# A change to a kernel

A Trainium2 kernel in raw Bass. Each change is traced through the code before it is run; then its result is given, and at the end why.

## The inputs

From the reference program:

~~~python
kernel_name = 'mk_adj_ffn_d1_adj_r2_0c1cb7'
~~~

The reference program's inputs, by name, type and shape:

~~~text
x: float32 [8192, 128]
adj: float32 [8192, 8192]
L0_gnn_W: float32 [128, 128]
L0_ffn_W_fx: float32 [512, 128]
L0_ffn_b_fx: float32 [512]
L0_ffn_W_x: float32 [512, 128]
L0_ffn_b_x: float32 [512]
L0_ffn_W_slice: float32 [64, 64]
L0_ffn_b_slice: float32 [64]
L0_ffn_temperature: float32 [1, 8, 1, 1]
L0_ffn_hy_in_w: float32 [1168, 512]
L0_ffn_hy_conv_w: float32 [640, 3]
L0_ffn_hy_conv_b: float32 [640]
L0_ffn_hy_dt_bias: float32 [8]
L0_ffn_hy_A_log: float32 [8]
L0_ffn_hy_D: float32 [8]
L0_ffn_hy_fcD_w: float32 [8, 512]
L0_ffn_hy_norm_w: float32 [512]
L0_ffn_hy_out_w: float32 [512, 512]
L0_ffn_out_w: float32 [128, 512]
L0_ffn_out_b: float32 [128]
~~~

## The kernel

This version passes the check below. Parts that the changes do not touch are left out, as marked.

~~~python
from collections import namedtuple
from contextlib import ExitStack, contextmanager
import concourse.bass as bass
from concourse import mybir
ALU = mybir.AluOpType
ACT = mybir.ActivationFunctionType
AX = mybir.AxisListType
F32 = mybir.dt.float32
F32R = mybir.dt.float32r
P = 128
D = 128
CH = 512
T4 = CH // P
RING = 4
H = 8
HD = 64
G = 64
HG = H * G
INNER = H * HD
NS = 64
CONV = INNER + 2 * NS
KW = 3
PROJ = 2 * INNER + 2 * NS + 2 * H
LN_EPS = 1e-5
EXP_MAX = 88.0
DECAY_MIN = -1.0e4
Chunk = namedtuple("Chunk", "n m J first")
Seg = namedtuple("Seg", "rounds chunks")
class Steps:
    def __init__(self, sem, names):
        self.sem, self.names = sem, names.split()
    def value(self, name, rnd=0):
        return rnd * len(self.names) + self.names.index(name) + 1
def wait_step(eng, steps, name, rnd=0):
    eng.wait_ge(steps.sem, steps.value(name, rnd))
@contextmanager
def rounds(eng, count):
    if count == 1:
        yield 0
    else:
        with eng.Fori(0, count) as g:
            yield g
def plan_first_reading(blocks):
    plan, n, m = [], 0, 0
    for K in range(blocks):
        a, b = divmod(K, RING)
        sums, both = [], []
        straight = [Chunk(n + i, None, RING * a + b + 1 + i, False) for i in range(RING - 1 - b)]
        n += len(straight)
        if straight:
            sums.append(Seg(1, straight))
        loops = blocks // RING - 1 - a
        if loops:
            sums.append(Seg(loops, [Chunk(n + i, None, RING * (a + 1) + i, False) for i in range(RING)]))
            n += RING * loops
        done = 0
        for k in (1, a - 1) if a else ():
            if k:
                both.append(Seg(k, [Chunk(n + i, m + i, RING * done + i, done == 0 and i == 0) for i in range(RING)]))
                n, m, done = n + RING * k, m + RING * k, done + k
        both.append(Seg(1, [Chunk(n + i, m + i, RING * a + i, a == 0 and i == 0) for i in range(b + 1)]))
        n += b + 1
        m += b + 1
        plan.append((sums, both))
    return plan, n, m
def plan_second_reading(blocks, n, m):
    plan = []
    for I in reversed(range(blocks - 1)):
        a, b = divmod(I, RING)
        segs = []
        straight = RING - 1 - b
        if straight:
            segs.append(Seg(1, [Chunk(n + i, m + i, I + 1 + i, i == 0) for i in range(straight)]))
            n, m = n + straight, m + straight
        loops = blocks // RING - 1 - a
        parts = [loops] if straight else [1, loops - 1]
        if not I:
            parts = [loops - 1, 1]
        done = 0
        for k in parts:
            if k:
                segs.append(Seg(k, [Chunk(n + i, m + i, RING * (a + 1 + done) + i, not segs and i == 0)
                                    for i in range(RING)]))
                n, m, done = n + RING * k, m + RING * k, done + k
        plan.append((I, segs))
    return plan, n, m
def gnn_slice_ffn(nc, x, adj, gnn_W, W_fx, b_fx, W_x, b_x, W_slice, b_slice, temperature, in_w, conv_w,
                  conv_b, dt_bias, A_log, Dp, fcD_w, norm_w, hy_out_w, out_w, out_b, out):
    N = x.shape[0]
    BL = N // CH
    TILES = N // P
    first_plan, n1, m1 = plan_first_reading(BL)
    second_plan, n2, m2 = plan_second_reading(BL, n1, m1)
    assert n1 == BL * BL and n1 % RING == 0 and n2 % RING == 0 and m2 % 2 == 0
    SLICE_LAST = TILES + 4
    M0 = m1
    N0 = n1
    def sliced(m_base):
        i = m_base - M0
        k = i // 2
        return k if i > 0 and i % 2 == 1 and k <= TILES - 7 else None
    with ExitStack() as ctx:
        def sb(name, shape, dt=F32):
            return ctx.enter_context(nc.sbuf_tensor(name, shape, dt))
        def psum(name, shape):
            return ctx.enter_context(nc.psum_tensor(name, shape, F32))
        def sem(name):
            return ctx.enter_context(nc.semaphore(name))
# ... lines 109 to 112 left out
        bank_c = psum("bank_c", [P, CH])
# ... lines 114 to 120 left out
        s_lo = sb("s_lo", [P, 2, CH], F32R)
# ... lines 122 to 129 left out
        w_raw = sw
# ... lines 131 to 142 left out
        part = sb("part", [P, T4, BL])
# ... lines 144 to 169 left out
        sw_dram = nc.dram_tensor("sw_dram", [N, HG], F32, kind="Internal").ap()
        a_in = [sem(f"a_in{i}") for i in range(RING)]
        act_sum = sem("act_sum")
        dve_sum = sem("dve_sum")
        t_done = sem("t_done")
        hi_done = sem("hi_done")
        lo_done = sem("lo_done")
        sh_done = sem("sh_done")
        sl_done = sem("sl_done")
        mm_done = sem("mm_done")
# ... lines 180 to 185 left out
        w_landed = [sem(f"w_landed{i}") for i in range(2)]
# ... lines 187 to 212 left out
        units = [("in", in_w[r * P:min((r + 1) * P, PROJ), :], min(P, PROJ - r * P),
                  in_wT[:, :, r * P:min((r + 1) * P, PROJ)]) for r in range(-(-PROJ // P))]
        units += [("ho", hy_out_w[r * P:(r + 1) * P, :], P, hy_outT[:, :, r * P:(r + 1) * P])
                  for r in range(INNER // P)]
        units += [("fx", W_fx.rearrange("(t p) d -> p t d", p=P), P, W_fxT[:, :].rearrange("p (t d) -> p t d", t=T4))]
        units += [("ow", out_w[:, :], P, out_wT[:, :, :])]
        units += [("fd", fcD_w[:, :], H, fcD_T[:, :, :])]
        PER = 2
        unit_block = {u: u // PER for u in range(len(units))}
        c_uses = ["g", ("x", 0)]
        for K in range(BL):
            if K + 1 < BL:
                c_uses.append(("x", K + 1))
            c_uses += [("w", u) for u in unit_block if unit_block[u] == K]
        def c_use(u):
            return c_uses.index(u)
        w_sl = lnx[0:G, 0, 0:HD]
# ... lines 230 to 234 left out
        regions = [[ap, 0, size] for ap, size in (
            (supf, TILES * D), (logit[:, :, :].rearrange("p a g -> p (a g)"), 2 * HG),
            (expd[:, :, :].rearrange("p a g -> p (a g)"), 2 * HG))]
        def tmp(parts, *shape):
            size = 1
            for k in shape:
                size *= k
            region = next(r for r in regions if r[1] + size <= r[2])
            ap = region[0][0:parts, region[1]:region[1] + size]
            region[1] += size
            if len(shape) == 2:
                ap = ap.rearrange("p (a b) -> p a b", b=shape[1])
            return ap
        L = G
        KC = INNER // P
# ... lines 250 to 263 left out
        CK = KC + 2
# ... lines 265 to 307 left out
        MIX_V = Steps(sem("mix_v"), "snorm snorm_e rsnorm st_b st_s u uTc gpad C0 C1 xpad bpad c0 c1 c2 cb "
# ... lines 309 to 311 left out
        MIX_A = Steps(sem("mix_a"), "TT u_z cexp zexp dexp dln aexp dneg dec0 dec1 sqrt mhi")
        MIX_T = Steps(sem("mix_t"), "snorm st uT z xbc bc dt cb xtok seg0 seg1 fcd y ygT ot M")
        MIX_P = Steps(sem("mix_p"), "bdz")
# ... lines 315 to 320 left out
        def lin(base, step, g):
            return base + step * g
# ... lines 323 to 326 left out
        LAST_BLOCKS = [(r, n2 + r, m2 + r) for r in range(BL)]
        fin_m = [m1] + [segs[-1].chunks[-1].m + RING * (segs[-1].rounds - 1) + 1 for _, segs in second_plan]
        fin_xt = [sum(1 for m in range(m1, fm) if sliced(m) is not None) for fm in fin_m]
        def wide(vec, parts):
            return vec.partition_broadcast(parts)
        tiny = [
# ... lines 333 to 346 left out
        TINY_FIRST = 3
        TINY = 16 * (len(tiny) - TINY_FIRST)
        block = ctx.enter_context(nc.Block())
        @block.sync
        def _(sp):
            def load_x(i):
                b = i if i < BL else 2 * BL - 1 - i
                if 2 <= i < BL + 2:
                    wait_step(sp, prep_v, "norm", i - 2)
                if i >= BL + 2:
                    wait_step(sp, fin_v, "x1", i - BL - 2)
                sp.dma_start(x_in[:, i % 2], x_rows[b]).then_inc(x_landed[i % 2], 16)
            def load_w(u):
                kind, src, k, _ = units[u]
                if u >= 2:
                    sp.wait_ge(c_filled, c_use(("w", u - 2)) + 1)
                dst = w_raw[0:k, u % 2, :]
                if kind == "fx":
                    dst = dst.rearrange("p (t d) -> p t d", t=T4)
                sp.dma_start(dst, src).then_inc(w_landed[u % 2], 16)
            sp.dma_start(lnx[:, 1, :], gnn_W).then_inc(setup_in, 16)
            sp.dma_start(w_sl, W_slice).then_inc(setup_in, 16)
            sp.dma_start(w_x_c, W_x.rearrange("(h c) d -> c h d", c=HD)).then_inc(setup_in, 16)
            load_x(0)
            with nc.allow_non_contiguous_dma(reason="512 biases, turned"):
                for dst, src in tiny[:TINY_FIRST]:
                    sp.dma_start(dst, src).then_inc(logits_in, 16)
            def load(n, slot, K, J):
                sp.dma_start(a_ring[:, slot], a_rows[K][:, :, bass.ds(J * CH, CH)]).then_inc(a_in[slot], 16)
            for K, (sums, both) in enumerate(first_plan):
                if K + 1 < BL:
                    load_x(K + 1)
                for u in unit_block:
                    if unit_block[u] == K:
                        load_w(u)
                for seg in sums + both:
                    with rounds(sp, seg.rounds) as g:
                        for c in seg.chunks:
                            if seg in both and c.n - both[0].chunks[0].n >= RING:
                                sp.wait_ge(lo_done, lin(2 * (c.m - RING + 1), 2 * RING, g))
                            else:
                                if c.n >= RING - 1:
                                    sp.wait_ge(act_sum, lin(c.n - RING + 1, RING, g))
                                    sp.wait_ge(dve_sum, lin(c.n - RING + 1, RING, g))
                                if K and c.n - (sums + both)[0].chunks[0].n < RING:
                                    sp.wait_ge(t_done, 2 * both[0].chunks[0].m)
                            load(c.n, c.n % RING, K, lin(c.J, RING, g))
            load_x(BL)
            for I, segs in second_plan:
                load_x(2 * BL - 1 - I)
                for seg in segs:
                    with rounds(sp, seg.rounds) as g:
                        for c in seg.chunks:
                            if c.n < N0 + RING:
                                sp.wait_ge(act_sum, c.n - RING + 1)
                                sp.wait_ge(dve_sum, c.n - RING + 1)
                            sp.wait_ge(t_done, lin(2 * (c.m - RING + 1), 2 * RING, g))
                            load(c.n, c.n % RING, I, lin(c.J, RING, g))
            for i in range(2):
                sp.wait_ge(sw_out[i], 16 * (TILES // 2))
            def load_sw(r, n, m, g=0):
                sp.wait_ge(t_done, lin(2 * (m - RING + 1), 2 * RING, g))
                sp.dma_start(a_ring[:, n % RING], sw_rows[r + RING * g]).then_inc(a_in[n % RING], 16)
            def store_y(r, g=0):
                sp.wait_ge(y_done, lin(r + 1, RING, g))
                sp.dma_start(out_rows[g * -RING + (BL - 1 - r)], y_row[:, r % 2, :].rearrange("p (t d) -> p t d", t=T4))\
                    .then_inc(y_out[r % 2], 16)
# ... lines 414 to 421 left out
            for i in range(2):
                sp.wait_ge(y_out[i], 16 * (BL // 2))
        @block.tensor
        def _(pe):
            def turn(n, m, h, g=0):
                if h == 0:
                    pe.wait_ge(a_in[n % RING], lin(16 * (n // RING + 1), 16, g))
                if m >= 1:
                    pe.wait_ge(lo_done, lin(2 * (m - 1) + h + 1, 2 * RING, g))
                for s in range(2):
                    for t in range(T4):
                        at = s * CH + t * P
                        col = (2 * h + s) * P
                        ins = pe.transpose(turned[h][:, at:at + P], a_ring[:, n % RING, t, col:col + P], ident[:, :])
                ins.then_inc(t_done, 1)
            def contract(m, h, first, last, g=0, stat_hi=None, stat_lo=None, into=acc):
                pe.wait_ge(lo_done, lin(2 * m + h + 1, 2 * RING, g))
                slot = 2 * (m % 2) + h
                sh = s_hi[:, m % 2] if stat_hi is None else stat_hi
                sl = s_lo[:, m % 2] if stat_lo is None else stat_lo
                for s in range(2):
                    col = (2 * h + s) * P
                    mov_hi = hi[:, slot, s * CH:(s + 1) * CH]
                    mov_lo = lo[:, slot, s * CH:(s + 1) * CH]
                    opens = first and h == 0 and s == 0
                    closes = last and h == 1 and s == 1
                    pe.matmul(into[:, :], sh[:, col:col + P], mov_hi, start=opens, stop=False, skip_group_check=True)
                    pe.matmul(into[:, :], sh[:, col:col + P], mov_lo, start=False, stop=False, skip_group_check=True)
                    ins = pe.matmul(into[:, :], sl[:, col:col + P], mov_hi, start=False, stop=closes,
                                    skip_group_check=True)
                ins.then_inc(mm_done, 1)
            def chunk_sums(c, last, n_next, g=0):
                for h in range(2):
                    if n_next is not None:
                        turn(n_next, c.m + 1, h, g)
                    if h == 0:
                        pe.wait_ge(sl_done, lin(c.m + 1, RING, g))
                    contract(c.m, h, c.first, last, g)
            def weights_turned(use, src, k, cols):
                if use >= 1:
                    pe.wait_ge(c_copied, use)
                for t in range(T4):
                    ins = pe.transpose(bank_c[0:cols, t * P:t * P + k], src(t), ident[0:k, 0:k])
                ins.then_inc(c_filled, 1)
            def prepare(K):
                wait_step(pe, prep_v, "norm", K)
                weights_turned(c_use(("x", K)), lambda t: lnx[:, t, :], P, P)
                pe.wait_ge(c_copied, c_use(("x", K)) + 1)
                if K >= 2:
                    wait_step(pe, deg_v, "scaled", K - 2)
                bank = (bank_a, bank_b)[K % 2]
                for t in range(T4):
                    ins = pe.matmul(bank[:, t * D:(t + 1) * D], lnxT[:, t * P:(t + 1) * P], gnn_WT[:, :],
                                    start=True, stop=True)
                ins.then_inc(prep_t.sem, 1)
            pe.wait_ge(ident_ok, 4)
            pe.wait_ge(setup_in, 48)
            pe.transpose(bank_c[:, 0:P], lnx[:, 1, :], ident[:, :]).then_inc(c_filled, 1)
            pe.transpose(bank_a[0:HD, 0:G], w_sl, ident[0:G, 0:G]).then_inc(set_t.sem, 1)
            wait_step(pe, set_v, "wslT")
            for h in range(H):
                ins = pe.matmul(bank_a[:, h * G:(h + 1) * G], w_x_c[:, h, :], w_slT, start=True, stop=True)
            ins.then_inc(set_t.sem, 1)
            for h in range(H):
                ins = pe.matmul(bank_b[:, h * G:(h + 1) * G], b_x_wide[:, h, :], w_slT, start=True, stop=True)
            ins.then_inc(set_t.sem, 1)
            wait_step(pe, set_v, "blog")
            def prepare_weights(K):
                for u in unit_block:
                    if unit_block[u] == K:
                        k = units[u][2]
                        pe.wait_ge(w_landed[u % 2], 16 * (u // 2 + 1))
                        weights_turned(c_use(("w", u)), lambda t: w_raw[0:k, u % 2, t * P:(t + 1) * P], k, P)
            prepare(0)
            for h in range(2):
                turn(BL - 1, 0, h)
            prepare(1)
            prepare_weights(0)
            for K, (sums, both) in enumerate(first_plan):
                for i, seg in enumerate(both):
                    with rounds(pe, seg.rounds) as g:
                        for j, c in enumerate(seg.chunks):
                            last = i == len(both) - 1 and j == len(seg.chunks) - 1
                            if i == 0 and j == 0 and K >= 1:
                                pe.wait_ge(row_done, K)
                            n_next = c.n + 1
                            if last and K + 1 < BL:
                                n_next = first_plan[K + 1][1][0].chunks[0].n
                            chunk_sums(c, last, n_next, g)
                if K + 2 < BL:
                    prepare(K + 2)
                prepare_weights(K + 1)
            def finish(f):
                pe.wait_ge(fin_sums, f + 1)
                if f == 0:
                    wait_step(pe, deg_v, "scaled", BL - 1)
                else:
                    wait_step(pe, fin_v, "add", f - 1)
                    if fin_xt[f]:
                        pe.wait_ge(xtc_done, fin_xt[f])
                for t in range(T4):
                    ins = pe.transpose(bank_a[:, t * D:(t + 1) * D], row_st[:, t * P:(t + 1) * P], ident[:, :])
                ins.then_inc(fin_t.sem, 1)
            def slice_step(k, fins, g=0):
                R2 = RING // 2
                if 0 <= k < TILES:
                    pe.wait_ge(xa_done, lin(k + 1, R2, g))
                    wait_step(pe, fin_v, "add", fins - 1)
                    if k >= 1:
                        pe.wait_ge(xtc_done, lin(k, R2, g))
                    pe.transpose(bank_a[:, 0:P], xn_a[:, k % 2, :], ident[:, :]).then_inc(xt_done, 1)
                q = k - 1
                if 0 <= q < TILES:
                    if q >= 1:
                        pe.wait_ge(sm_done.sem, lin(sm_done.value("bias", q - 1), 3 * R2, g))
                    pe.wait_ge(xtc_done, lin(q + 1, R2, g))
                    pe.matmul(bank_c[:, :], xnT[:, q % 2, :], W_logT[:, :], start=True, stop=True).then_inc(lg_done, 1)
                q = k - 5
                if 0 <= q < TILES:
                    pe.wait_ge(sw_done.sem, lin(sw_done.value("weights", q), 2 * R2, g))
                    pe.wait_ge(xb_done, lin(q + 1, R2, g))
                    pe.matmul(bank_b[:, :], xn_b[:, q % 2, :], sw[:, q % 2, :], start=(q == 0), stop=(q == TILES - 1),
                              skip_group_check=True).then_inc(tt_done, 1)
# ... lines 545 to 565 left out
            def T_(name, rnd=0):
                return wait_step(pe, MIX_T, name)
            def inc(ins):
                ins.then_inc(MIX_T.sem, 1)
# ... lines 570 to 636 left out
            def back(r, g=0):
                pe.wait_ge(ot_done, lin(r + 1, RING, g))
                if r >= 1:
                    pe.wait_ge(y_done, lin(r, RING, g))
                for t in range(T4):
                    ins = pe.transpose(bank_a[:, t * D:(t + 1) * D], o_col[:, r % 2, t * P:(t + 1) * P], ident[:, :])
                ins.then_inc(nat_done, 1)
            def last_block(r, n, m, g=0, final=False, start=False):
                for h in range(2):
                    if not final:
                        turn(n + 1, m + 1, h, g)
                    if h == 0 and r >= 2:
                        pe.wait_ge(ot_done, lin(r - 1, RING, g))
                    contract(m, h, True, True, g, m_hi, m_lo, into=(acc, bank_c)[r % 2])
                if not start:
                    back(r - 1, g)
# ... lines 653 to 664 left out
        def _(act):
            def high(m, h, g=0):
                act.wait_ge(t_done, lin(2 * m + h + 1, 2 * RING, g))
                if m >= 2:
                    act.wait_ge(mm_done, lin(2 * (m - 2) + h + 1, 2 * RING, g))
                act.activation(hi[:, 2 * (m % 2) + h, :], turned[h][:, :], ACT.Copy).then_inc(hi_done, 1)
            def support_high(c, g=0):
                if c.m >= 2:
                    act.wait_ge(mm_done, lin(2 * (c.m - 1), 2 * RING, g))
                act.activation(s_hi[:, c.m % 2, :], supf[:, bass.ds(lin(c.J, RING, g) * CH, CH)], ACT.Copy)\
                    .then_inc(sh_done, 1)
            def row_sums(c, g=0):
                act.wait_ge(a_in[c.n % RING], lin(16 * (c.n // RING + 1), 16, g))
                if c.n >= 1:
                    act.wait_ge(act_sum, lin(c.n, RING, g))
                for t in range(2):
                    ins = act.activation(junk[:, t * CH:(t + 1) * CH], a_ring[:, c.n % RING, t, :], ACT.Copy,
                                         accum_out=part[:, t, bass.ds(lin(c.J, RING, g), 1)])
                ins.then_inc(act_sum, 1)
            def copy_c(use, dst, src):
                act.wait_ge(c_filled, use + 1)
                act.activation(dst, src, ACT.Copy).then_inc(c_copied, 1)
            def norm_root(K):
                wait_step(act, prep_v, "eps", K)
                act.activation(sd[:, :], mv[:, :, 1], ACT.Sqrt).then_inc(prep_a.sem, 1)
            def prepare(K):
                if K >= 1:
                    wait_step(act, prep_t, "support", K - 1)
                copy_c(c_use(("x", K)), lnxT[:, :], bank_c[:, :])
            def prepare_weights(K):
                for u in unit_block:
                    if unit_block[u] == K:
                        k, dst = units[u][2], units[u][3]
                        copy_c(c_use(("w", u)), dst,
                               bank_c[:, :].rearrange("p (t k) -> p t k", t=T4)[:, :, 0:k])
            def save_sums(K):
                act.wait_ge(mm_done, 2 * (first_plan[K][1][-1].chunks[-1].m + 1))
                act.activation(rows[:, BL - 1 - K, :], acc[:, :], ACT.Copy).then_inc(row_done, 1)
            copy_c(0, gnn_WT[:, :], bank_c[:, 0:P])
            norm_root(0)
            prepare(0)
            for K, (sums, both) in enumerate(first_plan):
                if K + 1 < BL:
                    norm_root(K + 1)
                for seg in sums:
                    with rounds(act, seg.rounds) as g:
                        for c in seg.chunks:
                            row_sums(c, g)
                for i, seg in enumerate(both):
                    with rounds(act, seg.rounds) as g:
                        for j, c in enumerate(seg.chunks):
                            row_sums(c, g)
                            if i == len(both) - 1 and j == len(seg.chunks) - 1:
                                wait_step(act, deg_v, "one", K)
                                act.activation(rsq[:, :], rsum[:, :], ACT.Sqrt).then_inc(deg_a.sem, 1)
                                high(c.m, 0, g)
                                wait_step(act, deg_v, "scaled", K)
                                support_high(c, g)
                                high(c.m, 1, g)
                            else:
                                support_high(c, g)
                                high(c.m, 0, g)
                                high(c.m, 1, g)
                            if i == 0 and j == 0:
                                if K >= 1:
                                    save_sums(K - 1)
                                if K + 1 < BL:
                                    prepare(K + 1)
                                prepare_weights(K)
            def slice_step(k, g=0):
                R2 = RING // 2
                if 0 <= k < TILES:
                    act.wait_ge(xt_done, lin(k + 1, R2, g))
                    if k >= 2:
                        act.wait_ge(lg_done, lin(k - 1, R2, g))
                    act.activation(xnT[:, k % 2, :], bank_a[:, 0:P], ACT.Copy).then_inc(xtc_done, 1)
                q = k - 2
                if 0 <= q < TILES:
                    act.wait_ge(sm_done.sem, lin(sm_done.value("shift", q), 3 * R2, g))
                    if q >= 2:
                        act.wait_ge(sw_done.sem, lin(sw_done.value("weights", q - 2), 2 * R2, g))
                    act.activation(expd[:, q % 2, :], logit[:, q % 2, :], ACT.Exp).then_inc(exp_done, 1)
# ... lines 747 to 762 left out
            def inc(ins):
                ins.then_inc(MIX_A.sem, 1)
# ... lines 765 to 787 left out
            def finish_columns(r, g=0):
                act.wait_ge(mm_done, lin(2 * (m2 + r + 1), 2 * RING, g))
                if r >= 2:
                    act.wait_ge(nat_done, lin(r - 1, RING, g))
                act.activation(o_col[:, r % 2, :], (acc, bank_c)[r % 2][:, :], ACT.Identity, bias=out_bc[:, 0:1])\
                    .then_inc(ot_done, 1)
            def last_block(r, n, m, g=0):
                high(m, 0, g)
                high(m, 1, g)
                if r >= 1:
                    finish_columns(r - 1, g)
# ... lines 799 to 805 left out
        def _(dve):
            def rest(m, h, g=0):
                dve.wait_ge(hi_done, lin(2 * m + h + 1, 2 * RING, g))
                slot = 2 * (m % 2) + h
                dve.tensor_tensor(lo[:, slot, :], turned[h][:, :], hi[:, slot, :], ALU.subtract).then_inc(lo_done, 1)
            def row_sums(c, g=0):
                dve.wait_ge(a_in[c.n % RING], lin(16 * (c.n // RING + 1), 16, g))
                dve.tensor_reduce(part[:, 2:T4, bass.ds(lin(c.J, RING, g), 1)],
                                  a_ring[:, c.n % RING, 2:T4, :], AX.X, ALU.add).then_inc(dve_sum, 1)
            def prepare(K):
                dve.wait_ge(x_landed[K % 2], 16 * (K // 2 + 1))
                for t in range(T4):
                    ins = dve.bn_stats(bn[:, t, :], x_in[:, K % 2, t, :])
                ins.then_inc(prep_v.sem, 1)
                wait_step(dve, prep_v, "stats", K)
                for t in range(T4):
                    ins = dve.bn_aggr(mv[:, t, :], bn[:, t, :])
                ins.then_inc(prep_v.sem, 1)
                wait_step(dve, prep_v, "aggr", K)
                dve.tensor_scalar(mv[:, :, 1], mv[:, :, 1], LN_EPS, None, ALU.add).then_inc(prep_v.sem, 1)
                wait_step(dve, prep_a, "sqrt", K)
                dve.reciprocal(rstd4[:, :], sd[:, :]).then_inc(prep_v.sem, 1)
                wait_step(dve, prep_v, "rstd", K)
                if K >= 1:
                    dve.wait_ge(c_filled, c_use(("x", K - 1)) + 1)
                else:
                    dve.wait_ge(c_filled, 1)
                    wait_step(dve, set_t, "wslT")
                for t in range(T4):
                    ins = dve.tensor_scalar(lnx[:, t, :], x_in[:, K % 2, t, :], mv[:, t, 0:1], rstd4[:, t:t + 1],
                                            ALU.subtract, ALU.mult)
                ins.then_inc(prep_v.sem, 1)
            def degrees(K):
                dve.wait_ge(act_sum, BL * (K + 1))
                dve.wait_ge(dve_sum, BL * (K + 1))
                dve.tensor_reduce(rsum[:, :], part[:, :, :], AX.X, ALU.add).then_inc(deg_v.sem, 1)
                wait_step(dve, deg_v, "rows", K)
                dve.tensor_scalar(rsum[:, :], rsum[:, :], 1.0, None, ALU.add).then_inc(deg_v.sem, 1)
                wait_step(dve, deg_a, "sqrt", K)
                dve.reciprocal(dcol[:, K * T4:(K + 1) * T4], rsq[:, :]).then_inc(deg_v.sem, 1)
                wait_step(dve, deg_v, "inv", K)
                wait_step(dve, prep_t, "support", K)
                bank = (bank_a, bank_b)[K % 2]
                dve.tensor_tensor(sup[:, K * T4:(K + 1) * T4, :], bank[:, :].rearrange("p (t d) -> p t d", t=T4),
                                  dcol[:, K * T4:(K + 1) * T4].unsqueeze(2).to_broadcast([P, T4, D]),
                                  ALU.mult).then_inc(deg_v.sem, 1)
            dve.wait_ge(logits_in, 16 * TINY_FIRST)
            dve.tensor_scalar(temp[:, :], temp[:, :], 1e-6, None, ALU.max).then_inc(set_v.sem, 1)
            wait_step(dve, set_v, "tmax")
            dve.reciprocal(rtemp[:, :], temp[:, :]).then_inc(set_v.sem, 1)
# ... lines 856 to 864 left out
            bl = b_log[:, :].rearrange("p (h g) -> p h g", h=H)
            dve.tensor_tensor(bl, bank_b[:, :].rearrange("p (h g) -> p h g", h=H),
                              bsl[:, :].unsqueeze(1).to_broadcast([P, H, G]), ALU.add).then_inc(set_v.sem, 1)
            wait_step(dve, set_v, "blog_sum")
            dve.tensor_tensor(bl, bl, rt, ALU.mult).then_inc(set_v.sem, 1)
            prepare(0)
            for K, (sums, both) in enumerate(first_plan):
                if K + 1 < BL:
                    prepare(K + 1)
                for seg in sums:
                    with rounds(dve, seg.rounds) as g:
                        for c in seg.chunks:
                            row_sums(c, g)
                for i, seg in enumerate(both):
                    with rounds(dve, seg.rounds) as g:
                        for j, c in enumerate(seg.chunks):
                            row_sums(c, g)
                            if i == len(both) - 1 and j == len(seg.chunks) - 1:
                                degrees(K)
                            rest(c.m, 0, g)
                            rest(c.m, 1, g)
            def finish(f):
                I = BL - 1 - f
                if f == 0:
                    dve.wait_ge(row_done, BL)
                    dve.tensor_copy(row_st[:, :], rows[:, f, :]).then_inc(fin_sums, 1)
                else:
                    dve.wait_ge(mm_done, 2 * fin_m[f])
                    dve.tensor_tensor(row_st[:, :], acc[:, :], rows[:, f, :], ALU.add).then_inc(fin_sums, 1)
                wait_step(dve, fin_t, "turned", f)
                dve.tensor_tensor(nat[:, :, :], bank_a[:, :].rearrange("p (t d) -> p t d", t=T4),
                                  sup[:, I * T4:(I + 1) * T4, :], ALU.add).then_inc(fin_v.sem, 1)
                wait_step(dve, fin_v, "add", f)
                dve.scalar_tensor_tensor(out=nat[:, :, :], in0=nat[:, :, :], scalar=0.0,
                                         in1=dcol[:, I * T4:(I + 1) * T4].unsqueeze(2).to_broadcast([P, T4, D]),
                                         op0=ALU.max, op1=ALU.mult).then_inc(fin_v.sem, 1)
                wait_step(dve, fin_v, "relu", f)
                i = BL + f
                dve.wait_ge(x_landed[i % 2], 16 * (i // 2 + 1))
                dve.tensor_tensor(x1[:, f * T4:(f + 1) * T4, :], nat[:, :, :], x_in[:, i % 2], ALU.add)\
                    .then_inc(fin_v.sem, 1)
            def slice_logits(k, g=0):
                R2 = RING // 2
                q = k - 1
                if 0 <= q < TILES:
                    lt = logit[:, q % 2, :].rearrange("p (h g) -> p h g", h=H)
                    dve.wait_ge(lg_done, lin(q + 1, R2, g))
                    if q >= 2:
                        dve.wait_ge(exp_done, lin(q - 1, R2, g))
                    dve.tensor_tensor(logit[:, q % 2, :], bank_c[:, :], b_log[:, :], ALU.add).then_inc(sm_done.sem, 1)
                    dve.wait_ge(sm_done.sem, lin(sm_done.value("bias", q), 3 * R2, g))
                    if q >= 1:
# ... lines 917 to 956 left out
                    def after(name):
                        dve.wait_ge(st_done.sem, lin(st_done.value(name, q), 7 * R2, g))
# ... lines 959 to 997 left out
            def V(name):
                wait_step(dve, MIX_V, name)
            def Aw(name):
                wait_step(dve, MIX_A, name)
            def Tw(name):
                wait_step(dve, MIX_T, name)
            order = iter(MIX_V.names)
            def inc(name, ins):
                assert next(order) == name, name
                ins.then_inc(MIX_V.sem, 1)
            def bc(ap, shape):
                return ap.unsqueeze(2).to_broadcast(shape)
# ... lines 1010 to 1123 left out
            def rows_out(r, g=0):
                dve.wait_ge(nat_done, lin(r + 1, RING, g))
                if r >= 2:
                    dve.wait_ge(y_out[r % 2], lin(16 * (r // 2), 16 * RING // 2, g))
                dve.tensor_tensor(y_row[:, r % 2, :].rearrange("p (t d) -> p t d", t=T4),
                                  bank_a[:, :].rearrange("p (t d) -> p t d", t=T4),
                                  x1[:, bass.ds(lin(r * T4, RING * T4, g), T4), :], ALU.add).then_inc(y_done, 1)
# ... lines 1131 to 1143 left out
        def _(pool):
            pool.memset(ident[:, :], 0.0).then_inc(ident_ok, 1)
            pool.memset(ones[:, :], 1.0)
            pool.memset(half[:, :], -0.5).then_inc(ident_ok, 1)
            pool.memset(sw_sum[:, :], 0.0)
            pool.memset(less[:, :], 1.0)
            pool.memset(more[:, :], 1.0)
            pool.memset(conv_ws[:, :, :], 0.0)
            pool.memset(conv_bs[:, :], 0.0).then_inc(ident_ok, 1)
            pool.wait_ge(ident_ok, 3)
            pool.affine_select(out=less[:, :], in_=less[:, :], compare_op=ALU.is_gt, fill=0.0, base=0,
                               pattern=[[1, L]], channel_multiplier=-1)
# ... lines 1156 to 1159 left out
            with nc.allow_non_contiguous_dma(reason="a few hundred parameters"):
                for dst, src in tiny[TINY_FIRST:]:
                    pool.dma_start(dst, src).then_inc(tiny_in, 16)
            def support_rest(c, g=0):
                pool.wait_ge(sh_done, lin(c.m + 1, RING, g))
                pool.tensor_tensor(s_lo[:, c.m % 2, :], supf[:, bass.ds(lin(c.J, RING, g) * CH, CH)],
                                   s_hi[:, c.m % 2, :], ALU.subtract).then_inc(sl_done, 1)
            def slice_step(k, g=0):
                R2 = RING // 2
                q = k - 3
                if 0 <= q < TILES:
                    s3 = sw[:, q % 2, :].rearrange("p (h g) -> p h g", h=H)
                    pool.wait_ge(rd_done.sem, lin(rd_done.value("inv", q), 2 * R2, g))
                    if q >= 2:
                        pool.wait_ge(tt_done, lin(q - 1, R2, g))
                        pool.wait_ge(sw_out[q % 2], lin(16 * (q // 2), 16, g))
                    pool.tensor_tensor(s3, expd[:, q % 2, :].rearrange("p (h g) -> p h g", h=H),
                                       rden[:, q % 2, :].unsqueeze(2).to_broadcast([P, H, G]), ALU.mult)\
                        .then_inc(sw_done.sem, 1)
                    pool.wait_ge(sw_done.sem, lin(sw_done.value("weights", q), 2 * R2, g))
                    pool.dma_start(sw_dram[bass.ds(lin(q * P, R2 * P, g), P), :], sw[:, q % 2, :])\
                        .then_inc(sw_out[q % 2], 16)
                    pool.tensor_tensor(sw_sum[:, :], sw_sum[:, :], sw[:, q % 2, :], ALU.add).then_inc(sw_done.sem, 1)
                q = k + 2
                if 0 <= q < TILES:
                    ti = lin(q, R2, g)
                    pool.wait_ge(st_done.sem, lin(st_done.value("var", q), 7 * R2, g))
                    pool.tensor_tensor(rstd[:, bass.ds(ti, 1)], vareps[:, q % 2:q % 2 + 1], half[:, :], ALU.pow)\
                        .then_inc(rstd_done, 1)
            for _, both in first_plan:
                for seg in both:
                    with rounds(pool, seg.rounds) as g:
                        for c in seg.chunks:
                            support_rest(c, g)
            for I, segs in second_plan:
                for seg in segs:
                    with rounds(pool, seg.rounds) as g:
                        for c in seg.chunks:
                            support_rest(c, g)
                            if c.m == M0:
# ... lines 1200 to 1204 left out
            for k in range(TILES - 6, SLICE_LAST + 1):
                slice_step(k)
            pool.wait_ge(fin_v.sem, fin_v.value("x1", BL - 1))
            pool.memset(bd, 0.0).then_inc(MIX_P.sem, 1)
INPUTS = ["x", "adj", "L0_gnn_W", "L0_ffn_W_fx", "L0_ffn_b_fx", "L0_ffn_W_x", "L0_ffn_b_x", "L0_ffn_W_slice",
          "L0_ffn_b_slice", "L0_ffn_temperature", "L0_ffn_hy_in_w", "L0_ffn_hy_conv_w", "L0_ffn_hy_conv_b",
          "L0_ffn_hy_dt_bias", "L0_ffn_hy_A_log", "L0_ffn_hy_D", "L0_ffn_hy_fcD_w", "L0_ffn_hy_norm_w",
          "L0_ffn_hy_out_w", "L0_ffn_out_w", "L0_ffn_out_b"]
def kernel(**inputs):
# ... lines 1214 to 1218 left out
    for name in INPUTS:
        a = np.ascontiguousarray(inputs[name])
        arrays[f"in_{name}"] = a
        args.append(nc.dram_tensor(f"in_{name}", a.shape, mybir.dt.from_np(a.dtype), kind="ExternalInput").ap())
    shape = tuple(inputs["x"].shape)
    out = nc.dram_tensor("out_x", shape, F32, kind="ExternalOutput").ap()
# ... lines 1225 to 1228 left out
~~~

## The check

Each version is built for the chip and then run in the instruction-level simulator with its race detector on. The run must end, and the outputs must be finite and agree with the reference within bounds. A version can fail by a data race, a semaphore race, a deadlock, NaN or inf, wrong values, a read of memory that it has not written, or a refusal by the build. The simulator fills memory that was never written with NaN and refuses most reads of bytes that still belong to an earlier tile. The race detector takes semaphore waits and drains, with what follows from them, as order. Queue order serves between TensorE's matmuls and transposes, except in the row-tile case below; on another engine it does not order a compute instruction's write after an earlier compute instruction's read, whatever the distance. It also counts as data races, when nothing orders them, two engines on one PSUM bank and 32-partition quadrant, reads included; two matmuls from different row tiles of one tiling mode into one bank and quadrant; and two Pool instructions in which different Q7 cores both read or both write the same 16 partitions, the cores being counted from each operand's start partition. A wait on an engine's compute instruction covers its earlier compute instructions. Most reads of SBUF or PSUM bytes last written under another tensor's name are refused, padding included.

## Change 1, to the kernel above

~~~diff
--- before.py
+++ after.py
@@ -24,7 +24,7 @@
 LN_EPS = 1e-5
 EXP_MAX = 88.0
 DECAY_MIN = -1.0e4
-Chunk = namedtuple("Chunk", "n m J first")
+Chunk = namedtuple("Chunk", "n m J k last")
 Seg = namedtuple("Seg", "rounds chunks")
 class Steps:
     def __init__(self, sem, names):
@@ -40,28 +40,37 @@
     else:
         with eng.Fori(0, count) as g:
             yield g
+def spread(a, b):
+    marks = [((i + 0.5) / len(a), 0, v) for i, v in enumerate(a)] + [((i + 0.5) / len(b), 1, v) for i, v in enumerate(b)]
+    return [v for _, _, v in sorted(marks)]
 def plan_first_reading(blocks):
     plan, n, m = [], 0, 0
+    groups = blocks // RING
     for K in range(blocks):
-        a, b = divmod(K, RING)
-        sums, both = [], []
-        straight = [Chunk(n + i, None, RING * a + b + 1 + i, False) for i in range(RING - 1 - b)]
-        n += len(straight)
-        if straight:
-            sums.append(Seg(1, straight))
-        loops = blocks // RING - 1 - a
-        if loops:
-            sums.append(Seg(loops, [Chunk(n + i, None, RING * (a + 1) + i, False) for i in range(RING)]))
-            n += RING * loops
-        done = 0
-        for k in (1, a - 1) if a else ():
-            if k:
-                both.append(Seg(k, [Chunk(n + i, m + i, RING * done + i, done == 0 and i == 0) for i in range(RING)]))
-                n, m, done = n + RING * k, m + RING * k, done + k
-        both.append(Seg(1, [Chunk(n + i, m + i, RING * a + i, a == 0 and i == 0) for i in range(b + 1)]))
-        n += b + 1
-        m += b + 1
-        plan.append((sums, both))
+        below, above = list(range(K)), list(range(K + 1, blocks))
+        if K < RING:
+            loop = above[RING:RING * (groups - 1)]
+            parts = [spread(above[:RING], below), loop, above[RING * (groups - 1):] + [K]]
+        elif K < RING * (groups - 1):
+            parts = [spread(above, below) + [K]]
+        else:
+            loop = below[RING:RING * (groups - 1)]
+            parts = [spread(above, below[:RING]), loop, below[RING * (groups - 1):] + [K]]
+        segs, k = [], 0
+        for part in parts:
+            looped = len(parts) > 1 and part is parts[1]
+            chunks = []
+            for J in part[:RING] if looped else part:
+                contracted = J <= K
+                chunks.append(Chunk(n, m if contracted else None, J, k if contracted and not looped else None, J == K))
+                n += 1
+                m += contracted
+                k += contracted
+            count = len(part) // RING if looped else 1
+            n += RING * (count - 1)
+            m += RING * (count - 1) * (chunks[0].m is not None)
+            segs.append(Seg(count, chunks))
+        plan.append(segs)
     return plan, n, m
 def plan_second_reading(blocks, n, m):
     plan = []
@@ -70,7 +79,7 @@
         segs = []
         straight = RING - 1 - b
         if straight:
-            segs.append(Seg(1, [Chunk(n + i, m + i, I + 1 + i, i == 0) for i in range(straight)]))
+            segs.append(Seg(1, [Chunk(n + i, m + i, I + 1 + i, i, False) for i in range(straight)]))
             n, m = n + straight, m + straight
         loops = blocks // RING - 1 - a
         parts = [loops] if straight else [1, loops - 1]
@@ -79,7 +88,7 @@
         done = 0
         for k in parts:
             if k:
-                segs.append(Seg(k, [Chunk(n + i, m + i, RING * (a + 1 + done) + i, not segs and i == 0)
+                segs.append(Seg(k, [Chunk(n + i, m + i, RING * (a + 1 + done) + i, i if not segs else None, False)
                                     for i in range(RING)]))
                 n, m, done = n + RING * k, m + RING * k, done + k
         plan.append((I, segs))
@@ -91,6 +100,13 @@
     TILES = N // P
     first_plan, n1, m1 = plan_first_reading(BL)
     second_plan, n2, m2 = plan_second_reading(BL, n1, m1)
+    contracted_at = {}
+    for segs in first_plan:
+        for seg in segs:
+            for r in range(seg.rounds):
+                contracted_at.update((c.n + RING * r, c.m + RING * r) for c in seg.chunks if c.m is not None)
+    n_at = {m: n for n, m in contracted_at.items()}
+    n_at[m1] = n1
     assert n1 == BL * BL and n1 % RING == 0 and n2 % RING == 0 and m2 % 2 == 0
     SLICE_LAST = TILES + 4
     M0 = m1
@@ -218,7 +234,8 @@
         units += [("ow", out_w[:, :], P, out_wT[:, :, :])]
         units += [("fd", fcD_w[:, :], H, fcD_T[:, :, :])]
         PER = 2
-        unit_block = {u: u // PER for u in range(len(units))}
+        FIRST_UNITS = RING
+        unit_block = {u: FIRST_UNITS + u // PER for u in range(len(units))}
         c_uses = ["g", ("x", 0)]
         for K in range(BL):
             if K + 1 < BL:
@@ -373,23 +390,27 @@
                     sp.dma_start(dst, src).then_inc(logits_in, 16)
             def load(n, slot, K, J):
                 sp.dma_start(a_ring[:, slot], a_rows[K][:, :, bass.ds(J * CH, CH)]).then_inc(a_in[slot], 16)
-            for K, (sums, both) in enumerate(first_plan):
+            for K, segs in enumerate(first_plan):
                 if K + 1 < BL:
                     load_x(K + 1)
                 for u in unit_block:
                     if unit_block[u] == K:
                         load_w(u)
-                for seg in sums + both:
+                for seg in segs:
                     with rounds(sp, seg.rounds) as g:
                         for c in seg.chunks:
-                            if seg in both and c.n - both[0].chunks[0].n >= RING:
-                                sp.wait_ge(lo_done, lin(2 * (c.m - RING + 1), 2 * RING, g))
-                            else:
-                                if c.n >= RING - 1:
-                                    sp.wait_ge(act_sum, lin(c.n - RING + 1, RING, g))
-                                    sp.wait_ge(dve_sum, lin(c.n - RING + 1, RING, g))
-                                if K and c.n - (sums + both)[0].chunks[0].n < RING:
-                                    sp.wait_ge(t_done, 2 * both[0].chunks[0].m)
+                            old = c.n - RING
+                            if old in contracted_at:
+                                sp.wait_ge(lo_done, 2 * (contracted_at[old] + 1))
+                            elif old >= 0:
+                                sp.wait_ge(act_sum, old + 1)
+                                sp.wait_ge(dve_sum, old + 1)
+                            if seg.rounds > 1:
+                                if c.m is not None:
+                                    sp.wait_ge(lo_done, lin(2 * (c.m - RING + 1), 2 * RING, g))
+                                else:
+                                    sp.wait_ge(act_sum, lin(old + 1, RING, g))
+                                    sp.wait_ge(dve_sum, lin(old + 1, RING, g))
                             load(c.n, c.n % RING, K, lin(c.J, RING, g))
             load_x(BL)
             for I, segs in second_plan:
@@ -456,16 +477,17 @@
                         turn(n_next, c.m + 1, h, g)
                     if h == 0:
                         pe.wait_ge(sl_done, lin(c.m + 1, RING, g))
-                    contract(c.m, h, c.first, last, g)
+                    contract(c.m, h, c.k == 0, last, g)
             def weights_turned(use, src, k, cols):
                 if use >= 1:
                     pe.wait_ge(c_copied, use)
                 for t in range(T4):
                     ins = pe.transpose(bank_c[0:cols, t * P:t * P + k], src(t), ident[0:k, 0:k])
                 ins.then_inc(c_filled, 1)
-            def prepare(K):
+            def turn_x(K):
                 wait_step(pe, prep_v, "norm", K)
                 weights_turned(c_use(("x", K)), lambda t: lnx[:, t, :], P, P)
+            def support(K):
                 pe.wait_ge(c_copied, c_use(("x", K)) + 1)
                 if K >= 2:
                     wait_step(pe, deg_v, "scaled", K - 2)
@@ -486,31 +508,33 @@
                 ins = pe.matmul(bank_b[:, h * G:(h + 1) * G], b_x_wide[:, h, :], w_slT, start=True, stop=True)
             ins.then_inc(set_t.sem, 1)
             wait_step(pe, set_v, "blog")
-            def prepare_weights(K):
-                for u in unit_block:
-                    if unit_block[u] == K:
-                        k = units[u][2]
-                        pe.wait_ge(w_landed[u % 2], 16 * (u // 2 + 1))
-                        weights_turned(c_use(("w", u)), lambda t: w_raw[0:k, u % 2, t * P:(t + 1) * P], k, P)
-            prepare(0)
+            def turn_weights(K, i):
+                u = PER * (K - FIRST_UNITS) + i
+                if 0 <= u and u in unit_block and unit_block[u] == K:
+                    k = units[u][2]
+                    pe.wait_ge(w_landed[u % 2], 16 * (u // 2 + 1))
+                    weights_turned(c_use(("w", u)), lambda t: w_raw[0:k, u % 2, t * P:(t + 1) * P], k, P)
+            turn_x(0)
+            support(0)
+            turn_x(1)
+            support(1)
             for h in range(2):
-                turn(BL - 1, 0, h)
-            prepare(1)
-            prepare_weights(0)
-            for K, (sums, both) in enumerate(first_plan):
-                for i, seg in enumerate(both):
+                turn(n_at[0], 0, h)
+            for K, segs in enumerate(first_plan):
+                for seg in segs:
                     with rounds(pe, seg.rounds) as g:
-                        for j, c in enumerate(seg.chunks):
-                            last = i == len(both) - 1 and j == len(seg.chunks) - 1
-                            if i == 0 and j == 0 and K >= 1:
+                        for c in seg.chunks:
+                            if c.m is None:
+                                continue
+                            if c.k == 0 and K >= 1:
                                 pe.wait_ge(row_done, K)
-                            n_next = c.n + 1
-                            if last and K + 1 < BL:
-                                n_next = first_plan[K + 1][1][0].chunks[0].n
-                            chunk_sums(c, last, n_next, g)
-                if K + 2 < BL:
-                    prepare(K + 2)
-                prepare_weights(K + 1)
+                            chunk_sums(c, c.last, n_at[c.m + 1], g)
+                            if c.k == 0 and 1 <= K < BL - 1:
+                                turn_x(K + 1)
+                            if c.k == 1 and K < BL - 1:
+                                support(K + 1)
+                            if c.k in (1, 2):
+                                turn_weights(K, c.k - 1)
             def finish(f):
                 pe.wait_ge(fin_sums, f + 1)
                 if f == 0:
@@ -687,34 +711,33 @@
             def norm_root(K):
                 wait_step(act, prep_v, "eps", K)
                 act.activation(sd[:, :], mv[:, :, 1], ACT.Sqrt).then_inc(prep_a.sem, 1)
-            def prepare(K):
+            def copy_x(K):
                 if K >= 1:
                     wait_step(act, prep_t, "support", K - 1)
                 copy_c(c_use(("x", K)), lnxT[:, :], bank_c[:, :])
-            def prepare_weights(K):
-                for u in unit_block:
-                    if unit_block[u] == K:
-                        k, dst = units[u][2], units[u][3]
-                        copy_c(c_use(("w", u)), dst,
-                               bank_c[:, :].rearrange("p (t k) -> p t k", t=T4)[:, :, 0:k])
+            def copy_weights(K, i):
+                u = PER * (K - FIRST_UNITS) + i
+                if 0 <= u and u in unit_block and unit_block[u] == K:
+                    k, dst = units[u][2], units[u][3]
+                    copy_c(c_use(("w", u)), dst, bank_c[:, :].rearrange("p (t k) -> p t k", t=T4)[:, :, 0:k])
             def save_sums(K):
-                act.wait_ge(mm_done, 2 * (first_plan[K][1][-1].chunks[-1].m + 1))
+                act.wait_ge(mm_done, 2 * (first_plan[K][-1].chunks[-1].m + 1))
                 act.activation(rows[:, BL - 1 - K, :], acc[:, :], ACT.Copy).then_inc(row_done, 1)
             copy_c(0, gnn_WT[:, :], bank_c[:, 0:P])
             norm_root(0)
-            prepare(0)
-            for K, (sums, both) in enumerate(first_plan):
+            copy_x(0)
+            for K, segs in enumerate(first_plan):
                 if K + 1 < BL:
                     norm_root(K + 1)
-                for seg in sums:
+                    if K == 0:
+                        copy_x(1)
+                for seg in segs:
                     with rounds(act, seg.rounds) as g:
                         for c in seg.chunks:
                             row_sums(c, g)
-                for i, seg in enumerate(both):
-                    with rounds(act, seg.rounds) as g:
-                        for j, c in enumerate(seg.chunks):
-                            row_sums(c, g)
-                            if i == len(both) - 1 and j == len(seg.chunks) - 1:
+                            if c.m is None:
+                                continue
+                            if c.last:
                                 wait_step(act, deg_v, "one", K)
                                 act.activation(rsq[:, :], rsum[:, :], ACT.Sqrt).then_inc(deg_a.sem, 1)
                                 high(c.m, 0, g)
@@ -725,12 +748,12 @@
                                 support_high(c, g)
                                 high(c.m, 0, g)
                                 high(c.m, 1, g)
-                            if i == 0 and j == 0:
-                                if K >= 1:
-                                    save_sums(K - 1)
-                                if K + 1 < BL:
-                                    prepare(K + 1)
-                                prepare_weights(K)
+                            if c.k == 0 and K >= 1:
+                                save_sums(K - 1)
+                            if c.k == 1 and K < BL - 1:
+                                copy_x(K + 1)
+                            if c.k in (2, 3):
+                                copy_weights(K, c.k - 2)
             def slice_step(k, g=0):
                 R2 = RING // 2
                 if 0 <= k < TILES:
@@ -868,21 +891,18 @@
             wait_step(dve, set_v, "blog_sum")
             dve.tensor_tensor(bl, bl, rt, ALU.mult).then_inc(set_v.sem, 1)
             prepare(0)
-            for K, (sums, both) in enumerate(first_plan):
+            for K, segs in enumerate(first_plan):
                 if K + 1 < BL:
                     prepare(K + 1)
-                for seg in sums:
+                for seg in segs:
                     with rounds(dve, seg.rounds) as g:
                         for c in seg.chunks:
                             row_sums(c, g)
-                for i, seg in enumerate(both):
-                    with rounds(dve, seg.rounds) as g:
-                        for j, c in enumerate(seg.chunks):
-                            row_sums(c, g)
-                            if i == len(both) - 1 and j == len(seg.chunks) - 1:
+                            if c.last:
                                 degrees(K)
-                            rest(c.m, 0, g)
-                            rest(c.m, 1, g)
+                            if c.m is not None:
+                                rest(c.m, 0, g)
+                                rest(c.m, 1, g)
             def finish(f):
                 I = BL - 1 - f
                 if f == 0:
@@ -1186,11 +1206,13 @@
                     pool.wait_ge(st_done.sem, lin(st_done.value("var", q), 7 * R2, g))
                     pool.tensor_tensor(rstd[:, bass.ds(ti, 1)], vareps[:, q % 2:q % 2 + 1], half[:, :], ALU.pow)\
                         .then_inc(rstd_done, 1)
-            for _, both in first_plan:
-                for seg in both:
-                    with rounds(pool, seg.rounds) as g:
-                        for c in seg.chunks:
-                            support_rest(c, g)
+            for segs in first_plan:
+                for seg in segs:
+                    if any(c.m is not None for c in seg.chunks):
+                        with rounds(pool, seg.rounds) as g:
+                            for c in seg.chunks:
+                                if c.m is not None:
+                                    support_rest(c, g)
             for I, segs in second_plan:
                 for seg in segs:
                     with rounds(pool, seg.rounds) as g:
~~~

### Trace

1. The diff, in order.
   - `Chunk` fields become `n m J k last`.
   - `spread` is new, and `plan_first_reading` returns one seg list per K.
   - The second plan carries `k` in place of `first`.
   - `contracted_at` and `n_at` are new maps.
   - `unit_block` is shifted by `FIRST_UNITS = 4`.
   - SP has new slot waits before writing `a_ring`.
   - PE splits `prepare` into `turn_x` and `support`, placed by `c.k`, and adds `turn_weights` (`bank_c`, `bank_a`/`bank_b`).
   - ACT gets `copy_x`, `copy_weights` and `save_sums`, placed by `c.k`.
   - DVE and Pool walk the new plan.

2. Plan counts. PROJ = 1168 gives 10 `in` units, and 4 + 1 + 1 + 1 more make 17. `unit_block` therefore reaches K = 4 + 8 = 12, and BL = 8192 / 512 = 16 (groups = 4).
   - K=0: above[:4], a loop over J=5..12 (2 rounds), then 13, 14, 15, 0. That is 16 chunks, and m=0 sits at n=15.
   - K=1: spread([2..5],[0]) = 2,3,0,4,5, so m=1 is n=18. The loop is J=6..13, then 14, 15, 1, and m=2 is n=31.
   - K=12: 3 + 4 straight, loop below[4:12], then [12], again 16.
   - K=4..11 have 16 straight chunks.
   - Loop J values are contiguous, so `lin(c.J, RING, g)` is right.
   - Totals are n1 = 256 and m1 = 136, as before. The last four chunks of K=15 are n=252..255, m=132..135, so the second reading's `t_done` and `act_sum` waits still name the right slots.

3. Is a slot overwritten while it is read? Its readers are ACT and DVE `row_sums` and PE `turn`. If old was contracted, SP waits `lo_done` for `2 * (contracted_at[old] + 1)`. `rest(m,1)` follows DVE's `row_sums` and waits `hi_done`. That comes after ACT's `row_sums`, and ACT waited `t_done`. All three readers are covered, and the removed `t_done` wait is implied. If old was not contracted, PE never reads it, and `act_sum` and `dve_sum` at old+1 suffice.

4. Loop rounds on SP. For K=1, n=21..24 in round 0 have old=17..20. The static wait for n=22 is `lo_done` 4, and round 1 uses `act_sum` lin(old+1), right because n-4 is then in the loop. For K=12 round 1, m-4 is n-4, and `lin(2*(c.m-3), 8, g)` is right. In round 0 the dynamic wait only asks for an earlier chunk, m-4. `contracted_at` holds every round, so the third segment's lookups hit.

5. PE turns ahead: `turn(n_at[c.m + 1], c.m + 1, h, g)`. At the last chunk of a contracted loop, round 0 leads to the next round and round 1 to the next segment. Both have n+1, so slot and count follow g. At m=0 it waits `a_in[2]` ≥ 80 for n=18. SP loads 16..18 against olds 12..14, which are uncontracted, so nothing depends on m=0.

6. Can the long gap before m=2 (n=31) hang? PE stands in `chunk_sums(m=1)` at `turn(31, 2, 0)`. Load 22 needs `lo_done` 4, which needs `turn(1,*)` from `chunk_sums(0)` and no matmul of m=1. ACT's `save_sums(0)` needs `mm_done` 2, already issued. Load 19 needs `lo_done` 2, for m=0, which PE has already turned, and the other loads up to 31 need only ACT and DVE sums, so loading proceeds.

7. `bank_c` handshake for K≥4. `c_uses` order is x(K+1), w0, w1.
   - PE order: after k=0 `turn_x`, after k=1 `support` then w0, after k=2 w1.
   - ACT order: k=1 copy x, k=2 copy w0, k=3 copy w1.
   - ACT at k=1 needs PE past `chunk_sums(k=0)`, which needs only chunk k=1 loaded. PE's `support` after k=1 needs ACT's copy at k=1, which depends on nothing later. The same shift by one holds for w0 and w1.
   - K=4 has k up to 4, and K=12's first segment has k=0..3, so every slot exists. The looped chunks have k None and fire nothing.

8. Early rows. x0 and x1 are done before the loop. ACT does `copy_x(0)`, `norm_root(1)`, `copy_x(1)`, and PE does `turn_x(0)`, `support(0)`, `turn_x(1)`, `support(1)`. `copy_x(1)` waits support 0, and DVE's `prepare(1)` waits `c_filled` 2 and gets `sqrt` from `norm_root(1)`. K=1 has k=0 and k=1 (last): `turn_x(2)` after k=0, ACT `copy_x(2)` after the last `high`, then `support(2)`, which waits scaled 0. No cycle appears.

9. PSUM banks. `support(K+1)` writes the bank that `degrees(K-1)` read, and it waits `deg_v` "scaled" K-1. `degrees(K)` reads the other bank. `lnxT` is rewritten only after `support` K. `lnx` is rewritten by DVE after `c_filled` of x(K). `acc` is restarted at `c.k == 0` after `row_done` K, and ACT saves it at its own k=0 without needing that matmul.

10. `part` and `sup`. K stays the last chunk of its row, so `degrees(K)` sees `act_sum` 16(K+1). ACT's next `row_sums` follow its wait on "scaled", so `part` is not overwritten under the reduce. DVE itself waits "rows". J<K blocks of `supf` were scaled in earlier rows that ACT has waited for.

11. `load_w(u)` at K waits `c_filled` of u-2, turned at K-1 after k=1 or k=2. All loads of K-1 are issued by then, so SP does not block its own producer. u=0 and u=1 need no wait. For K<4, u is negative and guarded. For K=12, u=17 is not in the dict.

12. PE opens `rounds(pe, 2)` for K=0..3 while every chunk is skipped, so the Fori has an empty body. Pool guards this case and PE does not. An empty counted loop changes no semaphore. The Trainium skill does not say whether such a loop is a problem, and this remains a small risk at the build.

13. Lines left out around the second reading (PE and ACT) may use chunk fields. `chunk_sums` itself takes `c.k == 0`, and in the second plan k=0 occurs only for the first chunk of a one-round segment, since a row with no straight chunks starts with a part of 1. So `start` is raised once per row.

14. Weighing. No fault is found in slot reuse, bank order, counts or progress. The riskiest new access is the SP write into `a_ring` behind mixed chunks, closed by `sp.wait_ge(lo_done, 2 * (contracted_at[old] + 1))`. The remaining doubt is the empty PE loop and the unseen lines. The forecast is a pass.

Verdict before the run: it passes the check (chance of passing: 86 in 100).

### Result

The version passed the check.

## Why change 1 passed

A near version read memory that it had not written, or went out of bounds:

~~~text
RuntimeError: Attempt to read data for sbuf tensor s_lo (id: 12) accessed memory that's uninitialized
~~~

From that version to this one:

~~~diff
--- before.py
+++ after.py
@@ -1209,5 +1209,5 @@
             for segs in first_plan:
                 for seg in segs:
-                    if seg.chunks[-1].m is not None:
+                    if any(c.m is not None for c in seg.chunks):
                         with rounds(pool, seg.rounds) as g:
                             for c in seg.chunks:
~~~

The Pool filter is the fragile place. `spread` can end a mixed segment on an uncontracted chunk. With 16 blocks, K=1 starts with J = 2, 3, 0, 4, 5: m=1 is J=0, and the last chunk has `m` None.

The near version tested `seg.chunks[-1].m is not None`, so Pool skipped that whole segment, and the first segments of K=2 and K=3 too. That is 1 + 2 + 3 = 6 calls of `support_rest`. Pool's next call was for m=2. It writes `s_lo[:, 0]` and raises `sl_done` to 2, exactly what PE awaits for m=1 with `pe.wait_ge(sl_done, lin(c.m + 1, RING, g))`. `contract` then reads `s_lo[:, 1]`, which nothing had written. This matches the message, which names `s_lo`; it does not name the instruction, so m=1 is the likely one.

`if any(c.m is not None for c in seg.chunks):` enters every segment that holds a contracted chunk. The inner `if c.m is not None:` then gives one increment per contracted chunk, so count m+1 means slot m % 2 has been filled for m. The deciding rule comes from the code: a counting semaphore carries no chunk identity. The refusal of the unwritten read comes from the message.

The trace in hindsight. The forecast was right. The plan count in step 2 already put K=1's contracted chunk before two uncontracted ones, but no step used it to check that Pool performs `support_rest` once per contracted m. Step 12 noticed the Pool guard only as protection from an empty loop, and step 14 placed the main risk in ring reuse, so the line that the near version breaks was left unexamined. The pass settles step 12's doubt for the build and the simulator: PE's two-round loop with no instructions is accepted; on a chip it is not run. Step 13 rested partly on left-out lines.

To carry over. When a plan begins to mix chunk kinds within one segment, check for each engine that its segment filter and chunk filter together give exactly the increments per chunk that another engine counts, taking a segment whose last chunk is of the other kind.
